# A change to a kernel

A Trainium2 kernel in raw Bass. Each change is traced through the code before it is run; then its result is given, and at the end why.

## The inputs

From the reference program:

~~~python
kernel_name = 'mk_xattn_ffn_d1_seqx_r4_57e658'
~~~

The reference program's inputs, by name, type and shape:

~~~text
x: float32 [4, 512, 256]
ctx_1024: float32 [4, 1601, 256]
L0_xattn_Wq: float32 [256, 256]
L0_xattn_bq: float32 [256]
L0_xattn_Wk: float32 [256, 256]
L0_xattn_bk: float32 [256]
L0_xattn_Wv: float32 [256, 256]
L0_xattn_bv: float32 [256]
L0_xattn_Wo: float32 [256, 256]
L0_xattn_bo: float32 [256]
L0_ffn_gate_w: float32 [8, 256]
L0_ffn_w_up: float32 [8, 768, 256]
L0_ffn_w_down: float32 [8, 256, 384]
L0_ffn_sg_gate: float32 [384, 256]
L0_ffn_sg_up: float32 [384, 256]
L0_ffn_sg_down: float32 [256, 384]
~~~

## The kernel

This version passes the check below. Parts that the changes do not touch are left out, as marked.

~~~python
from contextlib import ExitStack
import concourse.bass as bass
from concourse import mybir
P = 128
F32 = mybir.dt.float32
F32R = mybir.dt.float32r
BF16 = mybir.dt.bfloat16
I32 = mybir.dt.int32
ALU = mybir.AluOpType
ACT = mybir.ActivationFunctionType
AX = mybir.AxisListType
NUM_HEADS = 16
# ... lines 13 to 15 left out
DMA = 16
def build(nc, x, ctxT, wqT, bq, wkT, bk, wvT, bv, woT, bo, gwT, wupT, wdnT, sgT, suT, sdT, out):
    B, S, D = x.shape
    H = NUM_HEADS
    DK = D // H
    HG = P // 32
    NG = H // HG
    HH = P // DK
    C = D // P
    QT = S // P
    N = B * S
    T = N // P
    E = gwT.shape[1]
    HALF = sgT.shape[1]
    M = HALF // P
    TOP_K = 2
    NT = (TOP_K * N + E * (P - 1)) // P
    NT += 1 - NT % 2
    assert M == B - 1
    NJ = TOP_K * T
    NCOL = 2
    NX = 4
    WHO = 2 * TOP_K
# ... lines 39 to 48 stand in the diff
        def sem(name):
            return ctx.enter_context(nc.semaphore(name))
        xn_d = nc.dram_tensor("normed_rows", (N + P, D + WHO), F32, kind="Internal").ap()
        acc = [nc.dram_tensor(f"sum_rows{i}", (N + P, D), F32, kind="Internal").ap() for i in range(2)]
        A = ctx.enter_context(nc.psum_tensor("set_a", [P, 4, 512], F32))
        Bk = ctx.enter_context(nc.psum_tensor("set_b", [P, 4, 512], F32))
        pv_bank = Bk[:, 3, :]
        xs_all = sb("x_res", [P, T, D])
        with nc.sbuf_tensor("w_down", [P, M, E * D], F32) as wdn:
            pass
        wdn_lo = sb("w_down_lo", [P, M, E * D], F32R)
        wsg = sb("w_sg", [P, C, HALF])
        wsu = sb("w_su", [P, C, HALF])
        wsd = sb("w_sd", [P, M, D])
        gw = sb("gate_w", [P, C, E])
        ident = sb("ident", [P, P])
        identb = sb("identb", [P, P], BF16)
        maskb = sb("maskb", [P, P], BF16)
# ... lines 67 to 75 left out
        mean = sb("mean", [P, T])
        rstd = sb("rstd", [P, T])
        std = sb("std", [P, T])
        credit = sb("credit", [P, 2])
        KB = 256
# ... lines 81 to 86 stand in the diff
            pass
        moe = sb("moe", [P, MOE])
        e_xT_hi = sb("e_xT_hi", [P, 2, C, P], F32R)
        e_xT_lo = sb("e_xT_lo", [P, 2, C, P], F32R)
        e_x = sb("e_x", [P, NX, D + WHO])
        e_w = sb("e_w", [P, 2, TOP_K])
        with nc.sbuf_tensor("ahead_of_router", [P, 24 * KB], F32) as ahead:
            with nc.sbuf_tensor("router", [P, 24 * KB], F32) as router:
                pass
        ROUTER = 24 * KB
        wup_hi = sb("wup_hi", [P, C, E * 2 * HALF], F32R)
        with nc.sbuf_tensor("wup", [P, C, E * 2 * HALF], F32) as wup:
            pass
        wup_lo = sb("wup_lo", [P, C, E * 2 * HALF], F32R)
        wdn_hi = sb("w_down_hi", [P, M, E * D], F32R)
        region, size, used = [attention], [REGION], [0]
        def part(words):
            lo = used[0]
            used[0] += words
            assert used[0] <= size[0], used[0] / KB
            return region[0][:, lo:lo + words]
        def parts_of(tensor, words):
            region[0], size[0], used[0] = tensor, words, 0
        xnT = part(C * N).rearrange("p (c n) -> p c n", c=C)
        cT = part(C * N).rearrange("p (c n) -> p c n", c=C)
# ... lines 112 to 126 stand in the diff
        attnT = part(C * S).rearrange("p (c n) -> p c n", c=C)
        cV = part(C * S).rearrange("p (c n) -> p c n", c=C)
        wq = part(C * D).rearrange("p (c n) -> p c n", c=C)
        wk = part(C * D).rearrange("p (c n) -> p c n", c=C)
        wv = part(C * D).rearrange("p (c n) -> p c n", c=C)
        wo = part(C * D).rearrange("p (c n) -> p c n", c=C)
        bv_bc = part(D)
        bo_bc = part(D)
        rc = part(QT * H).rearrange("p (k h) -> p k h", k=QT)
        bqc = part(2)
        bkc = part(2)
        zeros = part(D + WHO)
        xs = [attn, attnT.rearrange("p c (k d) -> p (c k) d", d=D)]
        parts_of(moe, MOE)
        xn2 = part(T * D).rearrange("p (t d) -> p t d", t=T)
        xn2T = part(C * N).rearrange("p (c n) -> p c n", c=C)
        sg = part(M * S).rearrange("p (m n) -> p m n", m=M)
# ... lines 144 to 178 left out
        at_tile = part(NJ * NCOL * NT // 2).bitcast(BF16).rearrange("p (j c t) -> p j c t", j=NJ, c=NCOL)
        ld_x = [sem(f"ld_x{b}") for b in range(B)]
        ld_k, ld_q, ld_ctx, ld_v, ld_o, ld_cv, ld_moe, ld_up = (sem(n) for n in
            ("ld_k", "ld_q", "ld_ctx", "ld_v", "ld_o", "ld_cv", "ld_moe", "ld_up"))
        consts, pads, fills, pad_rows = sem("consts"), sem("pads"), sem("fills"), sem("pad_rows")
# ... lines 184 to 191 stand in the diff
        bo_added = sem("bo_added")
        pv_full, pv_free = sem("pv_full"), sem("pv_free")
        a_full, a_free, b_full, b_free = sem("a_full"), sem("a_free"), sem("b_full"), sem("b_free")
        p_masked, rc_ready, pool_turns = sem("p_masked"), sem("rc_ready"), sem("pool_turns")
        lt_full, lt_read, lg_read, logits_full, route, d_ready, ex_ready, sel_ready = (sem(n) for n in
            ("lt_full", "lt_read", "lg_read", "logits_full", "route", "d_ready", "ex_ready", "sel_ready"))
        rank_full, rank_read = sem("rank_full"), sem("rank_read")
        rconsts, experts_known = sem("rconsts"), sem("experts_known")
        hot_built, hot_full, lists_ready = sem("hot_built"), sem("hot_full"), sem("lists_ready")
        s_up, s_sg, s_h, s_y, s_yfree = (sem(n) for n in ("s_up", "s_sg", "s_h", "s_y", "s_yfree"))
        e_in = [sem(f"e_in{i}") for i in range(NX)]
        added = [sem("added0"), sem("added1")]
        dn_hi, dn_lo, e_hThi = sem("dn_hi"), sem("dn_lo"), sem("e_hThi")
        hot_read, ld_dn = sem("hot_read"), sem("ld_dn")
        y_in = [[sem(f"y_in{i}_{c}") for c in range(B)] for i in range(2)]
        y_added = sem("y_added")
        who_ready, who_stored, e_w2, e_wr = sem("who_ready"), sem("who_stored"), sem("e_w2"), sem("e_wr")
        up_hi, up_lo, wts_ready, e_xhi = (sem(n) for n in ("up_hi", "up_lo", "wts_ready", "e_xhi"))
# ... lines 210 to 236 stand in the diff
        B_ATT = B_GRP0 + B_SLOT
        B_PER = NG * B_SLOT + NA
# ... lines 239 to 245 stand in the diff
            return bank_set[:, n % 2 * 2:n % 2 * 2 + 2, :]
        SPLITS = 8
        EARLY = 4
        def piece(w, i):
            cut = C * E * 2 * HALF // SPLITS
            return w[:].rearrange("p c n -> p (c n)")[:, i * cut:(i + 1) * cut]
        def down_piece(w, i):
            return w[:, i // 2, i % 2 * E * D // 2:(i % 2 + 1) * E * D // 2]
        block = ctx.enter_context(nc.Block())
        @block.sync
        def _(sp):
            x_t = x.rearrange("b (k p) d -> b p k d", p=P)
            def load_x(b):
                sp.dma_start(xs_all[:, b * QT:(b + 1) * QT, :], x_t[b]).then_inc(ld_x[b], DMA)
            def load_ctx(b, done):
                sp.dma_start(cT[:, :, b * S:(b + 1) * S],
                             ctxT[b].rearrange("(c p) n -> p c n", p=P)[:, :, 0:S]).then_inc(done, DMA)
            load_x(0)
            sp.dma_start(wk, wkT.rearrange("(c p) n -> p c n", p=P)).then_inc(ld_k, DMA)
            load_ctx(0, ld_k)
            sp.dma_start(wq, wqT.rearrange("(c p) n -> p c n", p=P)).then_inc(ld_q, DMA)
            sp.dma_start(bqc, bq).then_inc(ld_q, DMA)
            sp.dma_start(bkc, bk).then_inc(ld_q, DMA)
            load_x(1)
            sp.dma_start(wv, wvT.rearrange("(c p) n -> p c n", p=P)).then_inc(ld_v, DMA)
            sp.dma_start(bv_bc, bv.partition_broadcast(P)).then_inc(ld_v, DMA)
            for b in range(2, B):
                load_x(b)
            for b in range(1, B):
                load_ctx(b, ld_ctx)
# ... lines 276 to 294 stand in the diff
            stack(2, 1)
            stack(3, 1)
            def batch(b, final):
                n_b = B_ATT + b * B_PER
                if not final:
                    sp.wait_ge(a_full, A_PRO + b * A_PER - 1)
                    sp.dma_start(cV, ctxT[bass.ds(b + 1, 1)].rearrange("o (c p) n -> p (o c) n", p=P)[:, :, 0:S]
                                 ).then_inc(ld_cv, DMA)
                if not final:
                    stack(0, 2 * b + 2)
                max_rows(2, n_b + MAX_AT)
                if not final:
                    sp.wait_ge(b_full, n_b + B_SLOT)
                    stack(1, 2 * b + 2)
                max_rows(3, n_b + B_SLOT + MAX_AT)
                if final:
                    for w, w_dram in ((wsg, sgT), (wsu, suT), (wsd, sdT), (gw, gwT)):
                        sp.dma_start(w[:], w_dram.rearrange("(c p) n -> p c n", p=P)).then_inc(ld_moe, DMA)
                    for rows in acc:
# ... lines 314 to 316 left out
                else:
                    stack(2, 2 * b + 3)
                    max_rows(0, n_b + 2 * B_SLOT + MAX_AT)
                    sp.wait_ge(b_full, n_b + 3 * B_SLOT)
# ... lines 321 to 324 left out
            sp.wait_ge(fills, 3)
            sp.dma_start(xn_d[N:N + P, :], zeros).then_inc(pad_rows, DMA)
# ... lines 327 to 332 left out
            for b in range(B - 1):
                sp.wait_ge(xs_ready, B + b + 1)
                sp.dma_start(rows_of(xn_d, b), xn2[:, b * QT:(b + 1) * QT, :]).then_inc(xn_stored, DMA)
            sp.wait_ge(a_free, A_ALL)
            sp.wait_ge(pad_rows, DMA)
            sp.wait_ge(acc_zeroed, 2 * DMA)
            for c in range(C):
                sp.dma_start(wup[:, c, :], wupT[c * P:(c + 1) * P]).then_inc(ld_up, DMA)
            sp.wait_ge(who_ready, TOP_K)
            sp.dma_start(xn_d[0:N, D:D + WHO].rearrange("(t p) i -> p t i", p=P), who).then_inc(who_stored, DMA)
            sp.wait_ge(e_up, NT)
            for i in (1, 0):
                sp.wait_ge(added[i], DMA * SUMS[i][NT])
                for b in range(B):
                    sp.dma_start(y_sum[i][:, b * QT:(b + 1) * QT, :], rows_of(acc[i], b)).then_inc(y_in[i][b], DMA)
            sp.wait_ge(stored, DMA * 2 * B)
        @block.gpsimd
        def _(pool):
            g = nc.gpsimd
            g.memset(ident[:], 0.0).then_inc(pads, 1)
            pool.wait_ge(pads, 1)
            g.affine_select(out=ident[:], in_=ident[:], compare_op=ALU.not_equal, fill=1.0, base=0,
                            pattern=[[-1, P]], channel_multiplier=1).then_inc(consts, 1)
            g.memset(identb[:], 0.0).then_inc(pads, 1)
            g.memset(maskb[:], 0.0).then_inc(pads, 1)
            g.memset(beforeb[:], 0.0).then_inc(pads, 1)
            g.memset(onesb[:], 1.0).then_inc(pads, 1)
            pool.wait_ge(pads, 5)
            g.affine_select(out=identb[:], in_=identb[:], compare_op=ALU.not_equal, fill=1.0, base=0,
                            pattern=[[-1, P]], channel_multiplier=1).then_inc(consts, 1)
            g.affine_select(out=maskb[:], in_=maskb[:], compare_op=ALU.is_ge, fill=MASKED, base=0,
                            pattern=[[-1, P]], channel_multiplier=1).then_inc(consts, 1)
# ... lines 365 to 371 stand in the diff
            g.memset(credit[:, 0:1], 0.0).then_inc(s_yfree, 1)
            g.memset(credit[:, 1:2], 0.0).then_inc(e_yr, 1)
            pool.wait_ge(ld_o, DMA * 2)
            pool.wait_ge(xs_ready, B)
            g.tensor_tensor(xs_all[:], xs_all[:],
                            bo_bc.rearrange("p (o d) -> p o d", o=1).to_broadcast([P, T, D]),
                            ALU.add).then_inc(bo_added, 1)
# ... lines 379 to 399 stand in the diff
                    g.affine_select(out=diag, in_=diag, compare_op=ALU.is_ge, fill=0.0, base=0,
                                    pattern=[[0, HG], [1, P]], channel_multiplier=-1).then_inc(p_masked, 1)
            mask_group(B_GRP0)
            with pool.Fori(0, B - 1) as b:
                for s in range(NG):
                    mask_group(B_ATT + b * B_PER + s * B_SLOT, split={0: 2 * b + 2, 2: 2 * b + 3}.get(s))
            for s in range(NG - 1):
                mask_group(B_ATT + (B - 1) * B_PER + s * B_SLOT, last=s == NG - 2)
            pool.wait_ge(a_free, A_ALL)
# ... lines 409 to 420 left out
            def count(dst, pattern, base, per_partition):
# ... lines 422 to 445 left out
            for t in range(NX, NX + 2):
                pool_turn(e_wr, t - NX + 1)
                rows_in_tile(t)
            for t in range(NT):
                if t + NX + 2 < NT:
                    pool_turn(e_wr, t + 3)
# ... lines 452 to 454 left out
        def _(pe):
            mm, tr = nc.tensor.matmul, nc.tensor.transpose
            def ln_transposes(b):
                pe.wait_ge(xs_ready, b + 1)
                for c in range(C):
                    for j in range(QT):
                        last = tr(Bk[:, 2 * LN_PAIR[b] + c, j * P:(j + 1) * P],
                                  xs[b % 2][:, j, c * P:(c + 1) * P], ident[:])
# ... lines 463 to 494 stand in the diff
                    pe.wait_ge(pv_free, count)
# ... lines 496 to 502 stand in the diff
                if tiles[0] == 0:
                    pe.wait_ge(a_free, n - 1)
                    if src is cV:
                        pe.wait_ge(ld_cv, DMA * b)
                for k in tiles:
                    for c in range(C):
                        last = mm(pair(A, par)[:, k // 2, (k % 2) * D:(k % 2 + 1) * D],
                                  src[:, c, k * P:(k + 1) * P], wv[:, c, :], start=c == 0, stop=c == C - 1)
                if tiles[-1] == QT - 1:
                    last.then_inc(a_full, 1)
            def project(par, a, half, b):
                w, src = ((wq, xnT), (wk, cT))[a]
                for c in range(C):
                    last = mm(pair(A, par)[:, a, :], w[:, c, half * P:(half + 1) * P],
                              src[:, c, bass.ds(b * S, S)], start=c == 0, stop=c == C - 1)
                return last
            pe.wait_ge(ld_k, 2 * DMA)
            for half in range(2):
                project(half, 1, half, 0)
            pe.wait_ge(consts, 1)
            ln_transposes(0)
            pe.wait_ge(b_free, 1)
            pe.wait_ge(ld_q, 3 * DMA)
            for half in range(2):
# ... lines 527 to 533 stand in the diff
                rowmax_scores(0, j, 3 + j, 3 + j)
            maxima(MAX_0, B + 2, 1, first=True)
            ln_transposes(1)
            pe.wait_ge(b_free, MAX_0 + 1)
            ln_transposes(2)
            pe.wait_ge(b_free, LN_JOB[1] + 1)
# ... lines 540 to 542 left out
            def slot(g, count, n_b, par_b, rows=None, projection=None, wait_rows=None,
                     pv=True):
                at = 0
                if projection:
                    projection(*rows)
# ... lines 548 to 550 left out
                for kind, j in SLOT:
                    if kind == "R" and rows:
                        rowmax_scores((g + 1) % NG, j, rows[0] + at + j, rows[1] + at + j)
                    elif kind == "PV" and pv:
# ... lines 555 to 561 stand in the diff
                        maxima(n_b + MAX_AT, par_b + MAX_AT, count + 2)
            pe.wait_ge(b_free, B_GRP0)
            slot(0, 0, B_GRP0, B_GRP0, (3 + A_GRP, 3 + A_GRP), wait_rows=(rows_in[1], DMA * 12), pv=False)
            pe.wait_ge(a_free, A_PRO)
            def ln2_transposes(b):
                pe.wait_ge(xs_ready, B + b + 1)
                for c in range(C):
                    n = B_LN2[b] + c
                    pe.wait_ge(b_free, n - 2)
                    for j in range(QT):
                        last = tr(bank(n)[:, j * P:(j + 1) * P], xn2[:, b * QT + j, c * P:(c + 1) * P], ident[:])
                    last.then_inc(b_full, 1)
            def logits(b):
# ... lines 575 to 578 left out
                pe.wait_ge(b_free, B_LN2[b] + C)
# ... lines 580 to 589 left out
            def batch(b, final):
                n_a, par_a = A_PRO + b * A_PER, A_PRO
                n_b, par_b = B_ATT + b * B_PER, B_ATT
                count = b * NG
                def next_half(half):
                    def projection(n, par):
                        pe.wait_ge(a_free, n - 1)
                        project(par, 0, half, b + 1)
                        project(par, 1, half, b + 1).then_inc(a_full, 1)
                    return None if final else projection
                for g in range(1, NG):
                    wait_rows = ((rows_in[g + 1], DMA * 12 * (b + 1)) if g + 1 < NG else
                                 (rows_in[0], DMA * 12 * (b + 2)) if not final else None)
                    projection = next_half(g // 2) if g != 2 else None
                    rows = None if final and g == 3 else (n_a, par_a)
                    slot(g, count + g, n_b, par_b, rows, projection, wait_rows)
# ... lines 606 to 615 left out
                else:
                    slot(0, count + NG, n_b, par_b, (n_a, par_a), wait_rows=(rows_in[1], DMA * 12 * (b + 2)))
                    n_a, par_a = n_a + A_GRP, par_a + A_GRP
                    n_b, par_b = n_b + B_SLOT, par_b + B_SLOT
                pe.wait_ge(pv_free, count + NG)
                for i in range(2):
                    pe.wait_ge(a_free, n_a - 1)
# ... lines 623 to 633 left out
                pe.wait_ge(a_free, n_a)
                for tiles in A_TILES:
                    pe.wait_ge(b_free, n_b - 2)
# ... lines 637 to 646 left out
                pe.wait_ge(a_free, n_a - 1)
                pe.wait_ge(b_free, n_b)
# ... lines 649 to 653 left out
                if not final:
                    pe.wait_ge(a_free, n_a)
# ... lines 656 to 680 left out
            pe.wait_ge(a_free, A_ALL)
# ... lines 682 to 717 left out
            def up(t, a, e):
                pe.wait_ge(e_xTr, t + 1)
                for i in range(2):
                    for c in range(C):
                        cols = bass.ds(e * (2 * HALF) + i * HALF, HALF)
                        dst = A[:, 2 * a + i, 0:HALF]
# ... lines 724 to 734 left out
            def down(t, a, e):
# ... lines 736 to 738 left out
                dst = Bk[:, 2, 0:D]
# ... lines 740 to 777 left out
            down(NT - 3, (NT - 3) % 2, e_last[0])
            hidden_t(NT - 1, (NT - 1) % 2)
            down(NT - 2, (NT - 2) % 2, e_last[1])
            down(NT - 1, (NT - 1) % 2, e_last[2])
# ... lines 782 to 785 left out
        @block.scalar
        def _(act):
            copy = lambda o, i: nc.scalar.activation(o, i, ACT.Copy)
            def deviations(i, lo, hi):
# ... lines 790 to 825 stand in the diff
                        max_rows(n, par)
                        n, par = n + 1, par + 1
                    act.wait_ge(b_full, n + 1)
# ... lines 829 to 836 stand in the diff
            def ln2_copies(b):
                for c in range(C):
                    n = B_LN2[b] + c
                    act.wait_ge(b_full, n + 1)
                    copy(xn2T[:, c, b * S:(b + 1) * S], bank(n)).then_inc(b_free, 1)
            def p_v(g, count):
                act.wait_ge(pv_full, count + 1)
                copy(oT[:, g, :], pv_bank).then_inc(pv_free, 1)
            def batch(b, final):
                n, par = B_ATT + b * B_PER, B_ATT
# ... lines 847 to 857 stand in the diff
                    p_v(NG - 1, count + NG - 1)
                    ln2_copies(0)
                    ln2_copies(1)
                    n, par = n + 2 * C, par + 2 * C
                else:
                    n, par = exps(n, par, (NG - 1, count + NG - 1))
                for tiles in A_TILES:
                    act.wait_ge(b_full, n + 1)
                    w = len(tiles) * P
                    copy(attnT.rearrange("p c n -> p (c n)")[:, tiles[0] * P:tiles[0] * P + w],
                         bank(par)[:, 0:w]).then_inc(b_free, 1)
# ... lines 869 to 872 left out
            exps(B_GRP0, B_GRP0)
# ... lines 874 to 876 left out
            def logits_copy(b):
                act.wait_ge(lt_full, b + 1)
                copy(lgT[b], LOGITS_IN[b][0:E, :]).then_inc(lt_read, 1)
# ... lines 880 to 895 left out
            def hi_parts(pieces):
                for i in pieces:
                    copy(piece(wup_hi, i), piece(wup, i)).then_inc(up_hi, 1)
# ... lines 899 to 917 left out
            def silu(t, a):
                act.wait_ge(e_up, t + 1)
                nc.scalar.activation(e_sg[:, a, :], A[:, 2 * a, 0:HALF], ACT.Silu).then_inc(e_sgr, 1)
            def hidden_t(t, a):
                act.wait_ge(e_ht, t + 1)
                copy(e_hT_hi[:, a], Bk[:, 1, 0:M * P].rearrange("p (c n) -> p c n", c=M)).then_inc(e_hThi, 1)
# ... lines 924 to 955 left out
        def _(dve):
            v = nc.vector
            def moments(i, lo, hi, seen):
# ... lines 959 to 963 left out
                v.tensor_tensor(a, me, mo, ALU.subtract).then_inc(ln_step, 1)
# ... lines 965 to 968 left out
                v.tensor_scalar(c, c, 1.0 / D, EPS, ALU.mult, ALU.add).then_inc(mean_done, 1)
# ... lines 970 to 973 left out
                v.reciprocal(rstd[:, lo:hi], std[:, lo:hi]).then_inc(mean_done, 1)
                dve.wait_ge(mean_done, 3 * i + 3)
            def normalised(b, dst):
                for j in range(QT):
                    t = b * QT + j
                    last = v.tensor_scalar(dst(j), xs_all[:, bass.ds(t, 1), :], mean[:, bass.ds(t, 1)],
                                           rstd[:, bass.ds(t, 1)], ALU.subtract, ALU.mult)
# ... lines 981 to 984 left out
                    v.bn_stats(stats[:, b * QT + j, :], xs_all[:, b * QT + j, :]).then_inc(st_done, 1)
            def values(n, half, par):
                dve.wait_ge(a_full, n + 1)
                for a, (bias, scale) in enumerate(((bqc, SCALE), (bkc, 1.0))):
# ... lines 989 to 1010 stand in the diff
                vv = pair(A, par).rearrange("p a (k h i) -> p (a k) h i", k=2, h=H)
                bb = bv_bc.rearrange("p (o h i) -> p o h i", o=1, h=H).to_broadcast([P, QT, H, DK])
                v.tensor_tensor(vaug[:, :, :, 0:DK], vv, bb, ALU.add).then_inc(a_free, 1)
            dve.wait_ge(fills, 3)
            dve.wait_ge(ld_v, DMA * 2)
            add_v(2, 2)
            for b in range(2, B):
                statistics(b)
# ... lines 1019 to 1052 stand in the diff
                        dve.wait_ge(b_full, LN_JOB[b - 2] + 1)
                        normalised(b, lambda j: xs[b % 2][:, j:j + 1, :]).then_inc(xs_ready, 1)
            def down_lo(i):
                dve.wait_ge(dn_hi, i + 1)
                v.tensor_tensor(down_piece(wdn_lo, i), down_piece(wdn, i), down_piece(wdn_hi, i),
                                ALU.subtract).then_inc(dn_lo, 1)
            def batch(b, final):
                n, par = A_PRO + b * A_PER, A_PRO
                for g in range(1, NG + 1):
                    splits = g in (1, 3) and not final
                    if final and g >= NG - 1:
# ... lines 1064 to 1077 left out
                for i in range(2):
# ... lines 1079 to 1081 left out
                    v.reciprocal(rci, o[:, :, :, DK]).then_inc(rc_ready, 1)
                    dve.wait_ge(rc_ready, 2 * b + i + 1)
                    v.tensor_tensor(attn[:, 2 * i:2 * i + 2, :].rearrange("p k (h i) -> p k h i", h=H),
                                    o[:, :, :, 0:DK],
                                    rci.rearrange("p k (h o) -> p k h o", o=1).to_broadcast([P, 2, H, DK]),
                                    ALU.mult).then_inc(a_free, 1)
# ... lines 1088 to 1094 left out
                rows = xs_all[:, bass.ds(b * QT, QT), :]
                v.tensor_tensor(rows, pair(A, par).rearrange("p a (k d) -> p (a k) d", k=2), rows,
                                ALU.add).then_inc(a_free, 1)
                dve.wait_ge(a_free, n + 1)
# ... lines 1099 to 1118 left out
            v.tensor_copy(lg, A[:, 2, 0:TE].rearrange("p (t e) -> p t e", e=E)).then_inc(lg_read, 1)
# ... lines 1120 to 1124 left out
            def shared_y(b):
                dve.wait_ge(s_y, b + 1)
                rows = xs_all[:, bass.ds(b * QT, QT), :]
# ... lines 1128 to 1140 left out
            v.tensor_tensor(dl, m2, m1, ALU.subtract).then_inc(d_ready, 1)
# ... lines 1142 to 1192 left out
            def lo_part(i):
                dve.wait_ge(up_hi, i + 1)
                v.tensor_tensor(piece(wup_lo, i), piece(wup, i), piece(wup_hi, i), ALU.subtract).then_inc(up_lo, 1)
# ... lines 1196 to 1206 left out
            v.tensor_reduce(tok, lists, AX.X, ALU.add).then_inc(hot_read, 1)
# ... lines 1208 to 1215 left out
            def rows_lo(t, a):
                dve.wait_ge(e_xhi, t + 1)
                v.tensor_tensor(e_xT_lo[:, a], Bk[:, 0, 0:C * P].rearrange("p (c n) -> p c n", c=C),
                                e_xT_hi[:, a], ALU.subtract).then_inc(e_xTr, 1)
            def weights(t, x, first=False):
# ... lines 1221 to 1223 left out
                v.scalar_tensor_tensor(out=both, in0=e_x[:, x, D + TOP_K:D + WHO], scalar=expert_f[:, bass.ds(t, 1)],
                                       in1=e_x[:, x, D:D + TOP_K], op0=ALU.is_equal, op1=ALU.mult).then_inc(e_w2, 1)
                dve.wait_ge(e_w2, t + 1)
                v.tensor_reduce(weight_of[:, bass.ds(t, 1)], both, AX.X, ALU.add).then_inc(e_wr, 1)
            def hidden(t, a):
                dve.wait_ge(e_sgr, t + 1)
                v.tensor_tensor(e_h[:, a, :], A[:, 2 * a + 1, 0:HALF], e_sg[:, a, :], ALU.mult).then_inc(e_hr, 1)
            def hidden_lo(t, a):
                dve.wait_ge(e_hThi, t + 1)
                v.tensor_tensor(e_hT_lo[:, a], Bk[:, 1, 0:M * P].rearrange("p (c n) -> p c n", c=M),
                                e_hT_hi[:, a], ALU.subtract).then_inc(e_hTr, 1)
# ... lines 1235 to 1285 left out
            for m in range(M):
                shared_h(3, m)
                add_sum(1, slice(m * QT, (m + 1) * QT), (y_in[1][m], DMA))
            add_sum(1, slice(T - QT, T), (y_in[1][B - 1], DMA))
            for c in range(2 * B):
                dve.wait_ge(y_added, c // 2 + 1)
                add_sum(0, slice(2 * c, 2 * c + 2), (y_in[0][c // 2], DMA))
            dve.wait_ge(s_y, B)
            for i in range(2):
                dve.wait_ge(y_added, B + 2 * (B - 1) + i + 1)
                rows = xs_all[:, (B - 1) * QT + 2 * i:(B - 1) * QT + 2 * i + 2, :]
                v.tensor_tensor(rows, Bk[:, 2 + i, :].rearrange("p (k d) -> p k d", k=2), rows,
                                ALU.add).then_inc(s_yfree, 1)
def kernel(x, ctx_1024, L0_xattn_Wq, L0_xattn_bq, L0_xattn_Wk, L0_xattn_bk, L0_xattn_Wv, L0_xattn_bv,
           L0_xattn_Wo, L0_xattn_bo, L0_ffn_gate_w, L0_ffn_w_up, L0_ffn_w_down, L0_ffn_sg_gate,
           L0_ffn_sg_up, L0_ffn_sg_down):
    import numpy as np
# ... lines 1303 to 1310 stand in the diff
        "wqT": by_group(np.transpose(L0_xattn_Wq)), "bq": np.transpose(by_group(L0_xattn_bq).reshape(2, -1)),
        "wkT": by_group(np.transpose(L0_xattn_Wk)), "bk": np.transpose(by_group(L0_xattn_bk).reshape(2, -1)),
        "wvT": np.transpose(L0_xattn_Wv), "bv": L0_xattn_bv,
        "woT": np.transpose(L0_xattn_Wo), "bo": L0_xattn_bo,
        "gwT": np.transpose(L0_ffn_gate_w),
        "wupT": np.transpose(L0_ffn_w_up, (2, 0, 1)).reshape(L0_ffn_w_up.shape[2], -1),
        "wdnT": np.transpose(L0_ffn_w_down, (2, 0, 1)).reshape(L0_ffn_w_down.shape[2], -1),
        "sgT": np.transpose(L0_ffn_sg_gate),
        "suT": np.transpose(L0_ffn_sg_up),
        "sdT": np.transpose(L0_ffn_sg_down),
    }
    arrays = {k: np.ascontiguousarray(v) for k, v in arrays.items()}
    nc = bacc.Bacc("TRN2", target_bir_lowering=False, num_devices=1, dynamic_dma_scratch_size=4096)
    aps = {k: nc.dram_tensor(f"in_{k}", a.shape, mybir.dt.from_np(a.dtype), kind="ExternalInput").ap()
           for k, a in arrays.items()}
    out = nc.dram_tensor("out", x.shape, mybir.dt.from_np(np.dtype(x.dtype)), kind="ExternalOutput").ap()
# ... lines 1327 to 1329 left out
~~~

## The check

Each version is built for the chip and then run in the instruction-level simulator with its race detector on. The run must end, and the outputs must be finite and agree with the reference within bounds. A version can fail by a data race, a semaphore race, a deadlock, NaN or inf, wrong values, a read of memory that it has not written, or a refusal by the build. The simulator fills memory that was never written with NaN and refuses most reads of bytes that still belong to an earlier tile. The race detector takes semaphore waits and drains, with what follows from them, as order. Queue order serves between TensorE's matmuls and transposes, except in the row-tile case below; on another engine it does not order a compute instruction's write after an earlier compute instruction's read, whatever the distance. It also counts as data races, when nothing orders them, two engines on one PSUM bank and 32-partition quadrant, reads included; two matmuls from different row tiles of one tiling mode into one bank and quadrant; and two Pool instructions in which different Q7 cores both read or both write the same 16 partitions, the cores being counted from each operand's start partition. A wait on an engine's compute instruction covers its earlier compute instructions. Most reads of SBUF or PSUM bytes last written under another tensor's name are refused, padding included.

## Change 1, to the kernel above

~~~diff
--- before.py
+++ after.py
@@ -39,10 +39,11 @@
     SUM_OF = [t % 2 for t in range(NT)]
     SUMS = [[SUM_OF[:t].count(i) for t in range(NT + 1)] for i in range(2)]
     SCALE = float(DK) ** -0.5
-    Q_PART = (0, 0, 1, 1, 0, 2)
-    K_PART = (0, 1, 0, 1, 2, 0)
+    Q_PART = (0, 1, 0)
+    K_PART = (0, 0, 1)
     ROWS = DK * len(Q_PART)
-    assert S == 512 and D == 256 and H == 2 * HH and ROWS == 96
+    HIGH = P // 2
+    assert S == 512 and D == 256 and H == 2 * HH and ROWS == 48 and HG == 4
     with ExitStack() as ctx:
         def sb(name, shape, dt=F32):
             return ctx.enter_context(nc.sbuf_tensor(name, shape, dt))
@@ -81,6 +82,17 @@
         REGION = 140 * KB
         with nc.sbuf_tensor("attention", [P, REGION], F32) as attention:
             pass
+        STACKS_AT = 2 * C * N + sum(HG * (S - P * k) for k in range(QT))
+        STACKS = 2 * (H // 2) * S + 2 * 2 * S + QT * 2 * HG + S + P
+        with nc.sbuf_tensor("ahead_of_stacks", [P, STACKS_AT], F32):
+            with nc.sbuf_tensor("qstack", [P, H // 2, S], F32R) as qstack, \
+                    nc.sbuf_tensor("kstack", [P, H // 2, S], F32R) as kstack, \
+                    nc.sbuf_tensor("qk_hi", [P, 2, S], F32R) as qk_hi, \
+                    nc.sbuf_tensor("qk_lo", [P, 2, S], F32R) as qk_lo, \
+                    nc.sbuf_tensor("mparts", [P, QT, 2, 2, 2], F32R) as mparts, \
+                    nc.sbuf_tensor("mrows", [P, S], F32R) as mrows, \
+                    nc.sbuf_tensor("identr", [P, P], F32R) as identr:
+                pass
         MOE = 39 * KB
         with nc.sbuf_tensor("e_hT_hi", [P, 2, M, P], F32R) as e_hT_hi, \
                 nc.sbuf_tensor("e_hT_lo", [P, 2, M, P], F32R) as e_hT_lo:
@@ -112,15 +124,9 @@
         pT_at = [sum(HG * (S - P * j) for j in range(k)) for k in range(QT + 1)]
         pT_all = part(pT_at[QT])
         pT = [pT_all[:, pT_at[k]:pT_at[k + 1]].rearrange("p (h q) -> p h q", h=HG) for k in range(QT)]
-        qstack = part(2 * HH * S // 2).bitcast(BF16).rearrange("p (a h n) -> p a h n", a=2, h=HH)
-        kstack = part(2 * HH * S // 2).bitcast(BF16).rearrange("p (a h n) -> p a h n", a=2, h=HH)
+        part(STACKS)
         val = part(2 * S).rearrange("p (a n) -> p a n", a=2)
-        rem = part(2 * S).rearrange("p (a n) -> p a n", a=2)
-        parts = part(2 * 3 * S // 2).bitcast(BF16).rearrange("p (a i n) -> p a i n", a=2, i=3)
-        mneg = part(QT * HG).rearrange("p (k h) -> p k h", k=QT)
-        mrem = part(QT * HG).rearrange("p (k h) -> p k h", k=QT)
-        mparts = part(QT * 3 * HG // 2).bitcast(BF16).rearrange("p (k i h) -> p k i h", k=QT, i=3)
-        mrows = part(S // 2).bitcast(BF16)
+        mneg = part(QT * HG).rearrange("p (k a r) -> p k a r", k=QT, a=2)
         vaug = part(QT * H * 32).rearrange("p (k h w) -> p k h w", k=QT, h=H)
         oT = part(NG * S).rearrange("p (g n) -> p g n", g=NG)
         attn = part(QT * D).rearrange("p (k d) -> p k d", k=QT)
@@ -184,8 +190,7 @@
         xn_stored, acc_zeroed = sem("xn_stored"), sem("acc_zeroed")
         st_done, ln_step, std_ready, xs_ready = sem("st_done"), sem("ln_step"), sem("std_ready"), sem("xs_ready")
         mean_done = sem("mean_done")
-        val_ready, part1_ready, rem_ready, part2_ready, parts_ready = (sem(n) for n in
-            ("val_ready", "part1_ready", "rem_ready", "part2_ready", "parts_ready"))
+        val_ready, hi_ready, lo_ready = sem("val_ready"), sem("hi_ready"), sem("lo_ready")
         rows_in = [sem(f"rows_in{g}") for g in range(NG)]
         mpart_step, mparts_ready, max_in = (sem(n) for n in
             ("mpart_step", "mparts_ready", "max_in"))
@@ -210,27 +215,24 @@
         e_xt, e_xTr, e_up, e_sgr, e_hr, e_ht, e_hTr, e_yf, e_yr = (sem(n) for n in
             ("e_xt", "e_xTr", "e_up", "e_sgr", "e_hr", "e_ht", "e_hTr", "e_yf", "e_yr"))
         stored = sem("stored")
-        def heads_in_pair(k):
-            return max(2, min(HG, 1024 // ((k + 1) * P)) & ~1)
-        def heads_in_bank(k):
-            return 1 if k < 2 else min(HG, 512 // (S - k * P))
-        R_JOBS = [(k, h, heads_in_pair(k)) for k in range(QT - 1, -1, -1) for h in range(0, HG, heads_in_pair(k))]
+        R_JOBS = [(3, (0,)), (3, (1,)), (2, (0,)), (2, (1,)), (1, (0, 1)), (0, (0, 1))]
         A_GRP = len(R_JOBS)
         A_PRO = 3 + 2 * A_GRP
         A_PER = NG * A_GRP + 2 + 2 + 1 + 1
         A_ALL = A_PRO + B * A_PER - 2 * A_GRP - 3
-        S_JOBS = [(k, h, heads_in_bank(k)) for k in range(QT) for h in range(0, HG, heads_in_bank(k))]
+        S_JOBS = [(k, a, pr, 1 if k < 2 else 2) for k in range(QT)
+                  for pr in (range(2) if k < 2 else range(1)) for a in range(2)]
         S_N = len(S_JOBS)
         B_SLOT = S_N + 1
-        SLOT = [("R", 0), ("PV", 0), ("R", 1), ("PV", 1), ("R", 2),
-                ("S", 0), ("R", 3), ("S", 1), ("R", 4), ("S", 2), ("S", 3), ("R", 5), ("S", 4), ("S", 5),
-                ("S", 6), ("S", 7), ("PV", 2), ("PV", 3), ("S", 8), ("MAX", 0), ("S", 9), ("S", 10)]
+        SLOT = [("R", 0), ("PV", 0), ("R", 1), ("PV", 1), ("R", 2), ("S", 0), ("S", 1), ("S", 2), ("R", 3),
+                ("S", 3), ("R", 4), ("S", 4), ("R", 5), ("S", 5), ("S", 6), ("S", 7), ("PV", 2), ("PV", 3),
+                ("S", 8), ("MAX", 0), ("S", 9), ("S", 10), ("S", 11)]
         LOGITS_IN = [A[:, 0, :], A[:, 1, :], pv_bank, A[:, 0, :]]
         assert A_ALL % 2 == 0
         MAX_AT = 9
         assert [n for kind, n in SLOT if kind == "R"] == list(range(A_GRP))
         assert [n for kind, n in SLOT if kind == "S"] == list(range(S_N))
-        A_TILES = [range(i, min(i + 3, C * QT)) for i in range(0, C * QT, 3)]
+        A_TILES = [range(i, i + 4) for i in range(0, C * QT, 4)]
         NA = len(A_TILES)
         LN_JOB, LN_PAIR, MAX_0 = (0, 2, 3, 4), (0, 0, 1, 0), 1
         B_GRP0 = B + 1
@@ -239,7 +241,7 @@
         B_LAST = B_ATT + B * B_PER - B_SLOT - 1 - NA
         B_LN2 = [B_LAST, B_LAST + C, B_LAST + 2 * C + NA, B_LAST + 3 * C + NA]
         assert B == 4
-        assert A_PER % 2 == 0 and B_PER % 3 == 0 and B_SLOT % 3 == 0
+        assert A_PER % 2 == 0 and B_PER % 3 == 0
         def bank(par):
             return Bk[:, (par - B) % 3, :]
         def pair(bank_set, n):
@@ -276,19 +278,22 @@
             sp.dma_start(wo, woT.rearrange("(c p) n -> p c n", p=P)).then_inc(ld_o, DMA)
             sp.dma_start(bo_bc, bo.partition_broadcast(P)).then_inc(ld_o, DMA)
             def stack(g, u):
-                half, mine = g // 2, slice(g % 2 * 64, g % 2 * 64 + 64)
-                heads = slice(g % 2 * HG, g % 2 * HG + HG)
-                for part, made in enumerate((part1_ready, part2_ready, parts_ready)):
+                for part, (made, src) in enumerate(((hi_ready, qk_hi), (lo_ready, qk_lo))):
                     for a, (dst, order) in enumerate(((qstack, Q_PART), (kstack, K_PART))):
                         sp.wait_ge(made, 2 * u + a + 1)
                         for j, part_of in enumerate(order):
-                            if part_of == part:
-                                sp.dma_start(dst[DK * j:DK * (j + 1), half, heads, :],
-                                             parts[mine, a, part, :]).then_inc(rows_in[g], DMA)
+                            for high in range(2):
+                                if part_of == part:
+                                    to, frm = HIGH * high + DK * j, HIGH * (g % 2) + 32 * high
+                                    sp.dma_start(dst[to:to + DK, 2 * g:2 * g + 2, :].bitcast(F32),
+                                                 src[frm:frm + 32, a, :].bitcast(F32)).then_inc(rows_in[g], DMA)
             def max_rows(g, n):
                 sp.wait_ge(b_free, n + 1)
-                h = g % 2 * HG
-                sp.dma_start(qstack[ROWS:ROWS + 3, g // 2, h:h + HG, :], mrows[0:3 * HG, :]).then_inc(max_in, DMA)
+                for high in range(2):
+                    to = HIGH * high + ROWS
+                    sp.dma_start(qstack[to:to + 2, 2 * g:2 * g + 2, :].bitcast(F32),
+                                 mrows[HG * high:HG * (high + 1), :].bitcast(F32)).then_inc(max_in, DMA)
+            sp.wait_ge(fills, 1)
             stack(0, 0)
             stack(1, 0)
             max_rows(0, MAX_0)
@@ -365,7 +370,7 @@
             g.affine_select(out=beforeb[:], in_=beforeb[:], compare_op=ALU.is_ge, fill=1.0, base=0,
                             pattern=[[-1, P]], channel_multiplier=1).then_inc(consts, 1)
             pool.wait_ge(consts, 4)
-            g.memset(kstack[ROWS:P], 1.0).then_inc(fills, 1)
+            g.memset(kstack[:].bitcast(F32), 1.0).then_inc(fills, 1)
             pool.wait_ge(fills, 1)
             g.memset(zeros, 0.0).then_inc(fills, 1)
             g.memset(vaug, 1.0).then_inc(fills, 1)
@@ -379,21 +384,14 @@
             def pool_turn(signal, count):
                 pool.wait_ge(signal, count)
                 pool.sem_inc(pool_turns)
-            def remainders(u):
+            def low_parts(u):
                 for a in range(2):
-                    pool_turn(part1_ready, 2 * u + a + 1)
-                    g.tensor_tensor(rem[:, a, :], val[:, a, :], parts[:, a, 0, :], ALU.subtract).then_inc(rem_ready, 1)
-            def part3(u):
-                for a in range(2):
-                    pool_turn(part2_ready, 2 * u + a + 1)
-                    g.tensor_tensor(parts[:, a, 2, :], rem[:, a, :], parts[:, a, 1, :],
-                                    ALU.subtract).then_inc(parts_ready, 1)
+                    pool_turn(hi_ready, 2 * u + a + 1)
+                    g.tensor_tensor(qk_lo[:, a, :], val[:, a, :], qk_hi[:, a, :], ALU.subtract).then_inc(lo_ready, 1)
             def mask_group(n, last=False, split=None):
                 if split is not None:
-                    remainders(split)
+                    low_parts(split)
                 for k in range(QT):
-                    if k == 2 and split is not None:
-                        part3(split)
                     jobs = sum(job[0] <= k for job in S_JOBS)
                     pool_turn(b_free, n + jobs + (1 if jobs > MAX_AT and not last else 0))
                     diag = pT[k][:, :, 0:P]
@@ -463,32 +461,34 @@
                 last.then_inc(b_full, 1)
             def rowmax_scores(g, j, n, par):
                 pe.wait_ge(a_free, n - 1)
-                k, h0, heads = R_JOBS[j]
+                k, prs = R_JOBS[j]
                 w = (k + 1) * P
-                in_bank = heads // 2 if k else HG
-                for i in range(heads):
-                    h = g % 2 * HG + h0 + i
-                    dst = pair(A, par)[:, i // in_bank, i % in_bank * w:(i % in_bank + 1) * w]
-                    mm(dst, qstack[0:ROWS, g // 2, h, k * P:w], kstack[0:ROWS, g // 2, h, 0:w],
-                       start=True, stop=False)
-                    last = mm(dst[:, k * P:w], identb[:], maskb[:], start=False, stop=True)
+                for i, pr in enumerate(prs):
+                    for high in range(2):
+                        rows = slice(HIGH * high, HIGH * high + ROWS)
+                        mm(pair(A, par)[:, high, i * w:(i + 1) * w], qstack[rows, 2 * g + pr, k * P:w],
+                           kstack[rows, 2 * g + pr, 0:w], start=True, stop=False, tile_position=(HIGH * high, 0))
+                    for high in range(2):
+                        last = mm(pair(A, par)[:, high, i * w + k * P:(i + 1) * w], identb[:], maskb[:],
+                                  start=False, stop=True)
                 last.then_inc(a_full, 1)
             def maxima(n, par, g_count, first=False):
                 pe.wait_ge(mparts_ready, g_count)
                 if not first:
                     pe.wait_ge(b_free, n - 2)
                 for k in range(QT):
-                    last = mm(bank(par)[0:3 * HG, k * P:(k + 1) * P],
-                              mparts[:, k].rearrange("p i h -> p (i h)"), identb[:], start=True, stop=True)
+                    last = mm(bank(par)[0:2 * HG, k * P:(k + 1) * P],
+                              mparts[:, k].rearrange("p a i r -> p (a i r)"), identr[:], start=True, stop=True)
                 last.then_inc(b_full, 1)
             def scoresT(g, j, n, par):
                 pe.wait_ge(b_free, n - 2)
-                k, h0, heads = S_JOBS[j]
+                k, high, pr, heads = S_JOBS[j]
                 w = S - k * P
+                rows = slice(HIGH * high, HIGH * high + ROWS + 2)
                 for i in range(heads):
-                    h = g % 2 * HG + h0 + i
-                    last = mm(bank(par)[:, i * w:(i + 1) * w], kstack[0:ROWS + 3, g // 2, h, k * P:(k + 1) * P],
-                              qstack[0:ROWS + 3, g // 2, h, k * P:S], start=True, stop=True)
+                    last = mm(bank(par)[:, i * w:(i + 1) * w], kstack[rows, 2 * g + pr + i, k * P:(k + 1) * P],
+                              qstack[rows, 2 * g + pr + i, k * P:S], start=True, stop=True,
+                              tile_position=(HIGH * high, 0))
                 last.then_inc(b_full, 1)
             def probs_v(g, count, k):
                 if k == 0:
@@ -496,7 +496,7 @@
                 pe.wait_ge(p_masked, count * QT + k + 1)
                 for h in range(HG):
                     last = mm(pv_bank[32 * h:32 * h + 32, k * P:S], vaug[:, k, HG * g + h, :],
-                              pT[k][:, h, :], start=k == 0, stop=k == QT - 1, tile_position=(0, 32 * h))
+                              pT[k][:, h % 2 * 2 + h // 2, :], start=k == 0, stop=k == QT - 1, tile_position=(0, 32 * h))
                 if k == QT - 1:
                     last.then_inc(pv_full, 1)
             def project_v(n, par, b, src=cV, tiles=range(QT)):
@@ -527,7 +527,7 @@
                 project(half, 0, half, 0).then_inc(a_full, 1)
             pe.wait_ge(ld_v, DMA * 2)
             project_v(2, 2, 0, cT)
-            pe.wait_ge(consts, 4)
+            pe.wait_ge(consts, 5)
             pe.wait_ge(fills, 3)
             pe.wait_ge(rows_in[0], DMA * 12)
             for j in range(A_GRP):
@@ -555,7 +555,7 @@
                         probs_v((g - 1) % NG, count - 1, j)
                     elif kind == "S":
                         if j == 0:
-                            pe.wait_ge(max_in, DMA * (count + 1))
+                            pe.wait_ge(max_in, 2 * DMA * (count + 1))
                         skip = 1 if rows and j >= MAX_AT else 0
                         scoresT(g, j, n_b + j + skip, par_b + j + skip)
                     elif kind == "MAX" and rows:
@@ -790,36 +790,33 @@
                 act.wait_ge(ln_step, 5 * (i + 1))
                 nc.scalar.activation(std[:, lo:hi], st_a[:, lo:hi], ACT.Sqrt).then_inc(std_ready, 1)
             deviations(0, 0, QT)
-            def part1(u, n, moved=None):
+            def hi_parts_of(u, n, moved=None):
                 if moved is not None:
                     groups, count = moved
                     for g in groups:
                         act.wait_ge(rows_in[g], DMA * 12 * count)
                 for a in range(2):
                     act.wait_ge(*((val_ready, u + 1), (a_free, n + 1))[a])
-                    copy(parts[:, a, 0, :], val[:, a, :]).then_inc(part1_ready, 1)
-            def part2(u):
-                for a in range(2):
-                    act.wait_ge(rem_ready, 2 * u + a + 1)
-                    copy(parts[:, a, 1, :], rem[:, a, :]).then_inc(part2_ready, 1)
+                    copy(qk_hi[:, a, :], val[:, a, :]).then_inc(hi_ready, 1)
             def ln_copy(b):
                 act.wait_ge(b_full, LN_JOB[b] + 1)
                 copy(xnT[:, :, b * S:(b + 1) * S], pair(Bk, LN_PAIR[b])).then_inc(b_free, 1)
             ln_copy(0)
-            part1(0, 0)
-            part2(0)
+            hi_parts_of(0, 0)
+            act.wait_ge(consts, 1)
+            copy(identr[:], ident[:]).then_inc(consts, 1)
             deviations(1, QT, T)
-            part1(1, 1, ((0, 1), 1))
-            part2(1)
+            hi_parts_of(1, 1, ((0, 1), 1))
             def max_rows(n, par):
                 act.wait_ge(b_full, n + 1)
-                copy(mrows[0:3 * HG, :], bank(par)[0:3 * HG, :]).then_inc(b_free, 1)
+                copy(mrows[0:2 * HG, :], bank(par)[0:2 * HG, :]).then_inc(b_free, 1)
             def down_hi(i):
                 if i == 0:
                     act.wait_ge(ld_dn, DMA * M)
                 copy(down_piece(wdn_hi, i), down_piece(wdn, i)).then_inc(dn_hi, 1)
-            def exps(n, par, pv=None, rows=True, split=None, down={}):
-                for j, (k, h, heads) in enumerate(S_JOBS):
+            def exps(n, par, pv=None, rows=True, down={}):
+                for j, (k, high, pr, heads) in enumerate(S_JOBS):
+                    h = 2 * high + pr
                     if pv and j == MAX_AT:
                         p_v(*pv)
                     if rows and j == MAX_AT:
@@ -829,8 +826,6 @@
                     nc.scalar.activation(pT[k][:, h:h + heads, :], bank(par)[:, 0:heads * (S - k * P)],
                                          ACT.Exp).then_inc(b_free, 1)
                     n, par = n + 1, par + 1
-                    if split is not None and (k, h + heads) == (1, HG):
-                        part2(split)
                     if j in down:
                         down_hi(down[j])
                 return n, par
@@ -847,11 +842,10 @@
                 n_a = A_PRO + b * A_PER
                 count = b * NG
                 for g in range(1, NG):
-                    u = None
                     if g != 2 and not final:
                         u, job = (2 * b + 2, n_a) if g == 1 else (2 * b + 3, n_a + 2 * A_GRP + 1)
-                        part1(u, job, ((2, 3), b + 1) if g == 1 else ((0, 1), b + 2))
-                    n, par = exps(n, par, (g - 1, count + g - 1), not (final and g == NG - 1), u,
+                        hi_parts_of(u, job, ((2, 3), b + 1) if g == 1 else ((0, 1), b + 2))
+                    n, par = exps(n, par, (g - 1, count + g - 1), not (final and g == NG - 1),
                                   {3: 2 * g - 2, 7: 2 * g - 1} if final else {})
                 if final:
                     deviations(2, 0, T - QT)
@@ -989,22 +983,16 @@
                     last = v.tensor_scalar(val[:, a, :], pair(A, par)[:, a, :], bias[:, half:half + 1], scale,
                                            ALU.add, ALU.mult)
                     last.then_inc(a_free if a else val_ready, 1)
-            def remainders(u):
+            def low_parts(u):
                 for a in range(2):
-                    dve.wait_ge(part1_ready, 2 * u + a + 1)
-                    v.tensor_tensor(rem[:, a, :], val[:, a, :], parts[:, a, 0, :], ALU.subtract).then_inc(rem_ready, 1)
-            def part3(u):
-                for a in range(2):
-                    dve.wait_ge(part2_ready, 2 * u + a + 1)
-                    last = v.tensor_tensor(parts[:, a, 2, :], rem[:, a, :], parts[:, a, 1, :], ALU.subtract)
-                    last.then_inc(parts_ready, 1)
+                    dve.wait_ge(hi_ready, 2 * u + a + 1)
+                    v.tensor_tensor(qk_lo[:, a, :], val[:, a, :], qk_hi[:, a, :], ALU.subtract).then_inc(lo_ready, 1)
             statistics(0)
             moments(0, 0, QT, QT)
             normalised(0, lambda j: xs[0][:, j:j + 1, :]).then_inc(xs_ready, 1)
             statistics(1)
             values(0, 0, 0)
-            remainders(0)
-            part3(0)
+            low_parts(0)
             values(1, 1, 1)
             def add_v(n, par):
                 dve.wait_ge(a_full, n + 1)
@@ -1019,34 +1007,23 @@
             moments(1, QT, T, T)
             normalised(1, lambda j: xs[1][:, j:j + 1, :]).then_inc(xs_ready, 1)
             def rowmax(j, n, par):
-                k, h, heads = R_JOBS[j]
+                k, prs = R_JOBS[j]
                 dve.wait_ge(a_full, n + 1)
-                if k:
-                    src = pair(A, par)[:, :, 0:heads // 2 * (k + 1) * P].rearrange("p a (h n) -> p a h n",
-                                                                                 h=heads // 2)
-                    dst = mneg[:, k, h:h + heads].rearrange("p (a h) -> p a h", a=2)
-                else:
-                    src = pair(A, par)[:, 0, :].rearrange("p (h n) -> p h n", h=HG)
-                    dst = mneg[:, k, :]
-                v.tensor_reduce(dst, src, AX.X, ALU.max, negate=True).then_inc(a_free, 1)
+                src = pair(A, par)[:, :, 0:len(prs) * (k + 1) * P].rearrange("p a (r n) -> p a r n", r=len(prs))
+                v.tensor_reduce(mneg[:, k, :, prs[0]:prs[0] + len(prs)], src, AX.X, ALU.max,
+                                negate=True).then_inc(a_free, 1)
             def max_parts(n, g_count):
                 dve.wait_ge(a_free, n)
-                s0 = (g_count - 1) * 3
-                v.tensor_copy(mparts[:, :, 0, :], mneg).then_inc(mpart_step, 1)
-                dve.wait_ge(mpart_step, s0 + 1)
-                v.tensor_tensor(mrem, mneg, mparts[:, :, 0, :], ALU.subtract).then_inc(mpart_step, 1)
-                dve.wait_ge(mpart_step, s0 + 2)
-                v.tensor_copy(mparts[:, :, 1, :], mrem).then_inc(mpart_step, 1)
-                dve.wait_ge(mpart_step, s0 + 3)
-                v.tensor_tensor(mparts[:, :, 2, :], mrem, mparts[:, :, 1, :], ALU.subtract).then_inc(mparts_ready, 1)
+                hi = mparts[:, :, :, 0, :]
+                v.tensor_copy(hi, mneg).then_inc(mpart_step, 1)
+                dve.wait_ge(mpart_step, g_count)
+                v.tensor_tensor(mparts[:, :, :, 1, :], mneg, hi, ALU.subtract).then_inc(mparts_ready, 1)
             for g in range(2):
                 for j in range(A_GRP):
                     n = 3 + g * A_GRP + j
                     rowmax(j, n, n)
                     if g == 0 and j == 1:
-                        remainders(1)
-                    if g == 0 and j == 3:
-                        part3(1)
+                        low_parts(1)
                 max_parts(3 + (g + 1) * A_GRP, g + 1)
                 if g == 0:
                     for b in range(2, B):
@@ -1303,8 +1280,8 @@
     import concourse.bacc as bacc
     from concourse.bass_utils import run_bass_kernel_spmd
     def by_group(a):
-        return np.transpose(np.reshape(a, (-1, 4, NUM_HEADS // 4, a.shape[-1] // NUM_HEADS)),
-                            (0, 1, 3, 2)).reshape(-1, a.shape[-1])
+        return np.transpose(np.reshape(a, (-1, 4, 2, 2, a.shape[-1] // NUM_HEADS)),
+                            (0, 1, 3, 4, 2)).reshape(-1, a.shape[-1])
     arrays = {
         "x": x,
         "ctxT": np.transpose(ctx_1024, (0, 2, 1)),
~~~

### Trace

1. Hunks in order.
- Constants: Q_PART/K_PART get three entries, ROWS = 48, HIGH = 64.
- Allocation: qstack, kstack, qk_hi, qk_lo, mparts, mrows and identr become named F32R tensors inside the attention range; `part(STACKS)` reserves it; rem, parts and mrem go.
- Semaphores: five become val_ready, hi_ready, lo_ready.
- Jobs: R_JOBS, S_JOBS, SLOT and A_TILES change; the B_SLOT % 3 assert goes.
- sync: stack, max_rows and a wait on fills.
- gpsimd: the memset covers all of kstack; low_parts replaces remainders and part3.
- PE: row-tiled rowmax_scores and scoresT, maxima, the pT index, consts 5, doubled max_in.
- ACT: hi_parts_of, and an identr copy that increments consts.
- DVE: low_parts, rowmax, and max_parts in two steps.
- Host: by_group permutes differently.

2. Do the named tensors sit exactly on the reserved words? B = 4, S = 512, C = 2, N = 2048. STACKS_AT = 8192 + 4·(512+384+256+128) = 13312, which is xnT + cT + pT_all. STACKS = 8192 + 2048 + 32 + 512 + 128 = 10912. The tensors are 4096 + 4096 + 1024 + 1024 + 32 + 512 + 128 = 10912. Old words up to vaug were 12088, new ones are 10912 + 1024 + 16 = 11952, so the region shrinks. No space fault.

3. Head order. by_group places head 4g + 2·r + high at row 64g + 32·high + 2d + r. stack reads 32 rows from `HIGH * (g % 2) + 32 * high` into [16, 2, 512], so row 2d + r goes to partition d, pair r. exps writes slot `2 * high + pr`, and probs_v reads `h % 2 * 2 + h // 2`, which is the same slot for h = 2·pr + high. For maxima, mparts row a·4 + i·2 + r lands in partition ROWS + i, pair r of side a. Values agree, and the terms are hi·hi, lo·hi and hi·lo.

4. Counts. Per stack, hi moves 2 + 2 pieces and lo 1 + 1, times two sides: 12, as in `DMA * 12`. max_rows makes two DMAs, matching `2 * DMA * (count + 1)`. A_GRP stays 6. S_N = 4+4+2+2 = 12, so B_SLOT = 13. NA = 2 and B_PER = 52 + 2 = 54, a multiple of 3, so the static par of a dynamic batch names the right bank. Within a batch par advances by plain addition, so B_SLOT % 3 is not needed. A four-tile A job is 512 columns, one bank.

5. PSUM and row tiles. rowmax_scores puts high = 0 in bank 0 of the pair and high = 1 in bank 1, so the concurrent row tiles use different banks. The second pair's start=True clears bits of a group already finished, and the mask then adds to columns just written. scoresT jobs j and j + 3 share a bank with opposite sides, but `pe.wait_ge(b_free, n - 2)` waits for the ACT read of job n - 3, itself after that matmul. These close.

6. Rows read by PE: 0:50 and 64:114. kstack is memset whole before the stacks (`sp.wait_ge(fills, 1)`), and qstack rows 48:50 and 112:114 come by max_rows. Nothing unwritten is read. Both sides of each DMA are bitcast to F32, so HWDGE does no cast. Whether the builder wants a rounding producer in front of an F32R matmul the Trainium skill does not say.

7. What protected val before? Old DVE order was values(0), remainders(0), part3(0), values(1). part3 waited on part2_ready, and ACT's part2 waited on rem_ready, so DVE's own reads of val were known complete before values(1) wrote it. The new order is:
 `values(0, 0, 0)`, `low_parts(0)`, `values(1, 1, 1)`.
low_parts reads val[:, a, :] on DVE and increments lo_ready. values(1) then does `dve.wait_ge(a_full, n + 1)`, a wait for a_full ≥ 2, and writes `val[:, a, :]`. Does a_full 2 depend on lo_ready? PE's projections for halves 0 and 1 wait on ld_k, consts, xs_ready, b_free 1 and ld_q only. The waits inside low_parts are for hi_ready 1 and 2, from ACT copies that precede the DVE reads. DVE never waits for lo_ready in this stretch. Thus reads and writes of val by DVE have only queue order between them, and the check does not take that as ordering a write after an earlier read. The conflict is on all 128 partitions of val and occurs on every run.

8. Does the same gap recur? For u = 1, low_parts(1) sits among the rowmax jobs; max_parts then waits for the `a_free` of a later rowmax, before the next batch's values. In the loop Pool's low_parts is followed by Pool's p_masked, which probs_v awaits before the slot-3 projection. Those close. mneg: the last read increments mparts_ready, PE's maxima wait for it before the next group's scores, and rowmax waits a_full. That closes too.

9. consts now has two incrementing engines. Pool makes four; ACT adds one after `act.wait_ge(consts, 1)`. Can `pool.wait_ge(consts, 4)` be met by three Pool increments plus ACT's? ACT's copy follows hi_parts_of(0, 0), whose chain through val_ready and a_free needs loads and ident, not Pool's later selects. So nothing in the printed lines orders ACT's increment after that wait. In time Pool is far ahead, since ACT waits for loads, normalisation and projections. It is a second fault, of the semaphore kind, though one that actual timing hides.

10. Weighing. The val overwrite is a plain unordered access pair present on every schedule, caused by dropping the round trip that part3 supplied. The mixed consts semaphore is the rival, and could be reported instead. Layout, head order, counts and banks hold up. The forecast is a data race on val between low_parts(0) and values(1).

Verdict before the run: it fails with a data race (chance of passing: 7 in 100).

### Result

The version failed with a semaphore race.

~~~text
SemaphoreRace: Activation (I-3679) increments semaphore 112:consts from 4 to 5 and is not ordered after Pool (I-342)'s wait for it >= 4, which can be met by Pool (I-332) (incremented it to 2), Pool (I-335) (incremented it to 3), Pool (I-338) (incremented it to 4) and also by Pool (I-332) (incremented it to 2), Pool (I-335) (incremented it to 3) and this update: on hardware the wait may pass after either.
~~~

## Trying a fix

Step 9 found it: Activation I-3679 is the identr copy, taking 112:consts from 4 to 5, and Pool I-342 holds the wait for 4. Its own semaphore cures this. Step 7's val overwrite needs `lo_ready` waited for as well.

~~~diff
--- before.py
+++ after.py
@@ -192,4 +192,5 @@
         mean_done = sem("mean_done")
         val_ready, hi_ready, lo_ready = sem("val_ready"), sem("hi_ready"), sem("lo_ready")
+        identr_ready = sem("identr_ready")
         rows_in = [sem(f"rows_in{g}") for g in range(NG)]
         mpart_step, mparts_ready, max_in = (sem(n) for n in
@@ -528,5 +529,6 @@
             pe.wait_ge(ld_v, DMA * 2)
             project_v(2, 2, 0, cT)
-            pe.wait_ge(consts, 5)
+            pe.wait_ge(consts, 4)
+            pe.wait_ge(identr_ready, 1)
             pe.wait_ge(fills, 3)
             pe.wait_ge(rows_in[0], DMA * 12)
@@ -805,5 +807,5 @@
             hi_parts_of(0, 0)
             act.wait_ge(consts, 1)
-            copy(identr[:], ident[:]).then_inc(consts, 1)
+            copy(identr[:], ident[:]).then_inc(identr_ready, 1)
             deviations(1, QT, T)
             hi_parts_of(1, 1, ((0, 1), 1))
@@ -994,4 +996,5 @@
             values(0, 0, 0)
             low_parts(0)
+            dve.wait_ge(lo_ready, 2)
             values(1, 1, 1)
             def add_v(n, par):
~~~

Only Pool then increments `consts`, and PE waits for four constants and separately for identr. The wait for `lo_ready` at 2 counts two increments already issued by DVE, so it cannot deadlock, and it orders both reads of val before `values(1, 1, 1)`. One semaphore is added after five became three. The remaining risk is a fault further on, in the row tiles or in left-out lines that meet the new layout. Chance of passing: 76 in 100.

The patched version passed the check.

The run confirms that the build passes with both waits in place; it was not run on a chip. The patch cures the `consts` fault and keeps the whole change, at the price of one semaphore. `dve.wait_ge(lo_ready, 2)` makes DVE finish its two subtractions before it overwrites `val`. No run tested that hunk alone, so its need rests on the code and the check's rule.

## Why change 1 failed

For a wait for at least a count, an increment that it did not count, and that could help meet it in place of a counted one, is safe only when ordered after the wait or after the increments that it counted. The rule is the check's and the message's. Before the change the printed increments of `consts` were Pool's four `affine_select`s, and queue and waits of one engine kept them in turn.

Harm on a chip is unclear (not run). The first printed lines behind the Pool wait are memsets of `kstack`, `zeros` and `vaug`, which do not use the constants, and TensorE's wait for 5 still needs all five increments. The message says only that the wait may pass after either.

The trace in hindsight. Step 10 went wrong. Step 9 had found the reported fault exactly, but set it aside as "one that actual timing hides", and Step 10 ranked the `val` overwrite first, which Step 7 had said "occurs on every run". The check judges order, so timing excused neither; the remaining question was which comes first. The code suggests it: ScalarE's `identr` copy follows `hi_parts_of(0, 0)` directly, its `consts` wait likely long met. DVE, released by the same `hi_ready` increments, still has `low_parts(0)`'s second subtraction before `values(1, 1, 1)` can write `val`. The copy's increment is therefore likely met first.

Step 7's suspicion stands on the code: the removed `part3` waits used to prove the reads of `val` finished, and nothing printed replaces them. That the check would report it alone is not run. The patched version adds `dve.wait_ge(lo_ready, 2)`, and so has neither fault. The recounts in Steps 2 and 4 hold: 12088 and 11952 words, 12 DMAs, B_PER 54. Step 5 is inexact where the maxima job stands between: with `MAX_AT = 9`, jobs 7 and 9 share a bank, as do jobs 8 and 10, and each of these pairs is on one side. The wait on `b_free` covers them all the same.

To carry over. When a change lets a second engine increment a semaphore that one engine alone counted, check every wait on it that does not count the new increment but could be met by it in place of a counted one: that increment must be ordered after the wait, or after the increments that the wait counts. Do not discount a missing order because timing makes it unlikely to matter.
